# A change to a kernel

A Trainium2 kernel in Tile. Each change is traced through the code before it is run; then its result is given, and at the end why.

## The inputs

The reference program's inputs, by name, type and shape:

~~~text
x: float32 [16, 256, 320]
ctx_2048: float32 [16, 256, 512]
fside_S_0: float32 [256]
L0_xattn_Wq: float32 [320, 320]
L0_xattn_Wk: float32 [512, 320]
L0_xattn_Wv: float32 [512, 320]
L0_xattn_Wk_ip: float32 [512, 320]
L0_xattn_Wv_ip: float32 [512, 320]
L0_xattn_Wout: float32 [320, 320]
L0_xattn_bout: float32 [320]
L1_xattn_W_q: float32 [320, 320]
L1_xattn_W_k: float32 [512, 320]
L1_xattn_W_v: float32 [512, 320]
L1_xattn_W_k_ip: float32 [512, 320]
L1_xattn_W_v_ip: float32 [512, 320]
L1_xattn_W_out: float32 [320, 320]
L1_xattn_b_out: float32 [320]
~~~

## The kernel

This version passes the check below. Parts that the changes do not touch are left out, as marked.

~~~python
# ... lines 1 to 4 stand in the diff
from concourse import mybir
from concourse.masks import make_identity
# ... lines 7 to 13 stand in the diff
PSUM = bass.MemoryType.PSUM
DRAM = bass.MemoryType.DRAM
B = 16
S = 256
H = 20
HP = 24
D = 16
CP = 384
E = 512
T0 = 77
NIP = 4
BI = B * NIP
T1 = S - NIP
DUP = S // 2 - NIP
SCALE = 0.25
EPS2 = 1e-24
NG = H // 4
# ... lines 31 to 45 stand in the diff
    tc: tile.TileContext,
    xT_d: bass.AP,
    cT_d: bass.AP,
# ... lines 49 to 70 left out
):
    nc = tc.nc
    f = lambda ap: ap.bitcast(F32)
# ... lines 74 to 96 stand in the diff
    def buf(tag, shape, dtype=F32, bufs=1, name=None):
        if tag in ("wB", "wD", "vr"):
            return sb.tile(shape, dtype, tag=tag, name=name or tag, bufs=bufs)
        size = 1
        for d in shape[1:]:
            size *= d
        if tag not in slots:
            slots[tag] = [0, dtype] + [const_tile([128, max(size, words.get(tag, 0))], f"{tag}_{i}", dtype) for i in range(bufs)]
        n, kind, *ring = slots[tag]
        assert kind == dtype and len(ring) == bufs, tag
        slots[tag][0] += 1
        t = ring[n % bufs][: shape[0], :size]
        names = "abcd"[: len(shape) - 1]
        if len(names) > 1:
            t = t.rearrange(f"p ({' '.join(names)}) -> p {' '.join(names)}", **dict(zip(names, shape[1:])))
        return t
    def const_tile(shape, tag, dtype=F32):
        return const.tile(shape, dtype, tag=tag, name=tag)
    kd = [dram.tile([B // 2, 3, CP, 2, S], F32, name="kd0"), dram.tile([B, 3, CP, 1, S], F32, name="kd1")]
    vipd = dram.tile([BI, CP], F32, name="vipd")
    x1d = dram.tile([B, CP, S], F32, name="x1d")
# ... lines 118 to 121 left out
    tmask = const_tile([128, 7], "tmask")
# ... lines 123 to 126 left out
    def weights(w_d, tag, half=None):
        rows, n = w_d.shape
        kt = rows // 128
# ... lines 130 to 157 left out
    def prod(out, lhs, rhs, kt):
        terms = [(k, a, b) for k in range(kt) for a, b in ((0, 0), (0, 1), (1, 0))]
        first = last = None
        for i, (k, a, b) in enumerate(terms):
            last = mm(out, lhs(a, k), rhs(b, k), start=i == 0, stop=i == len(terms) - 1)
            first = first or last
        return first, last
    def context(b, n):
        tiles = []
        for k in range(0, 4, 3 - n):
            raw = buf("raw", [128, 512], bufs=SIZES["RAW"], name="craw")
            src = cT_d[:, b * S : (b + n) * S].rearrange("(k p) t -> p k t", p=128)
# ... lines 170 to 179 left out
    qs = [const_tile([128, 4, S], f"qs{i}", FR) for i in range(SIZES["NR"])]
    ks = [const_tile([128, 4, S], f"ks{i}", FR) for i in range(SIZES["NR"])]
# ... lines 182 to 189 left out
    V0W, V1W = 17, 21
    vr = [buf("vr", [128, 3, H * V0W + 16], bufs=2) for i in range(2)]
    vcols = lambda v, w: v[:, :, : H * w].rearrange("p t (h e) -> p t h e", e=w)
    for v in vr:
        nc.gpsimd.memset(v, 0.0)
        for t in range(2):
            nc.vector.tensor_scalar_add(
                vcols(v, V0W)[:, t, :, 16], vcols(v, V0W)[:, t, :, 16], tmask[:, t : t + 1]
            )
        nc.vector.memset(vcols(v, V0W)[:, 2, :, 16], 1.0)
    wq = [weights(wq0_d, "wE", tmask[:, 3:4])]
    wv0 = weights(wv0_d, "wC")
    wvi0 = weights_by_row(wvi0_d, 320)
    wo = [weights(wo0_d, "wF", tmask[:, 4:5])]
    mk = const_tile([128, 8], "mk")
    dma(mk, mk_d)
    bo = const_tile([128, 2, 3], "bo")
    dma(bo[:, 0, :], bo0_d)
# ... lines 208 to 214 stand in the diff
    rn = const_tile([128, BI], "rn")
    cipn = buf("raw", [128, 512], bufs=SIZES["RAW"], name="cipn")[:BI]
    dma(cipn, cip_d)
    sq = buf("raw", [128, 512], bufs=SIZES["RAW"], name="sq")[:BI]
    nc.vector.tensor_mul(sq, cipn, cipn)
    nrm = buf("mx", [128, 1], bufs=2, name="nrm")[:BI]
    nc.vector.tensor_reduce(nrm, sq, axis=AX.X, op=ALU.add)
    nc.scalar.activation(nrm, nrm, AF.Sqrt)
    nc.vector.tensor_scalar_max(nrm, nrm, 1e-12)
    nc.vector.reciprocal(nrm, nrm)
# ... lines 225 to 231 stand in the diff
    bmask = const_tile([128, CP], "bmask")
    dma(bmask, bmask_d)
    kmask = const_tile([128, 3, 32], "kmask")
    dma(kmask, kmask_d.rearrange("(m p) c -> p m c", p=128))
    def keys_out(d, m, kst):
        rows = slice(m * 128, (m + 1) * 128)
        for r, s in ((slice(0, 2), 0), (slice(2, 3), 1)):
            n = r.stop - r.start
            dma(
                d[r, rows].rearrange("r p b t -> p r (b t)"),
# ... lines 242 to 249 stand in the diff
        for m in range(3):
# ... lines 251 to 269 stand in the diff
            )
# ... lines 271 to 281 stand in the diff
        nc.scalar.activation(M[:, 0, T0:], src, AF.Copy, scale=0.5)
        nc.vector.scalar_tensor_tensor(M[:, 1, T0:], src, 0.5, f(M[:, 0, T0:]), op0=ALU.mult, op1=ALU.subtract)
        yield 1300
# ... lines 285 to 301 stand in the diff
        w1["k"] = weights(wk1_d, "wA")
        yield 100
        w1["v"] = weights(wv1_d, "wC")
        yield 100
        wvi1 = weights_by_column(wvi1_d)
# ... lines 307 to 313 stand in the diff
        ind1 = buf("ind", [2, 2, S], FR)
        nc.scalar.activation(ind1, ident[:2, :2].unsqueeze(2).to_broadcast([2, 2, S]), AF.Copy, scale=-1.0)
        w1["ind"] = ind1
        dma(vipd, vip)
        for i in range(2):
            v = buf("wD", [128, 2, 640], bufs=2, name="v1t")
            nc.gpsimd.memset(v, 0.0)
            nc.vector.memset(vcols(v, V1W)[:, 0, :, 16], 1.0)
            nc.vector.tensor_scalar_add(vcols(v, V1W)[:, 1, :, 16], vcols(v, V1W)[:, 1, :, 16], tmask[:, 2:3])
# ... lines 323 to 380 stand in the diff
                nc.vector.tensor_mul(vc[:, 0, :, 17:21], ip, rnb)
                nc.scalar.copy(G[:, 0, :], g[:, 0:128])
                nc.scalar.copy(G[:, 1, 4:], g[:, 128:T1])
                nc.vector.tensor_sub(G[:, 4, :], g[:, 0:128], f(G[:, 0, :]))
            else:
                tm = tmask[:, 2:3]
                nc.vector.scalar_tensor_tensor(vc[:, 1, :, 17:21], ip, tm, rnb, op0=ALU.mult, op1=ALU.mult)
                nc.scalar.activation(G[:, 2, :], g[:, 0:128], AF.Copy, scale=tm)
                nc.scalar.activation(G[:, 3, 4:], g[:, 128:T1], AF.Copy, scale=tm)
                nc.vector.scalar_tensor_tensor(
                    G[:, 5, :], g[:, 0:128], tm, f(G[:, 2, :]), op0=ALU.mult, op1=ALU.subtract
                )
                nc.vector.tensor_scalar_mul(G[:, 5, :], f(G[:, 5, :]), 2.0)
                nc.vector.scalar_tensor_tensor(
                    G[:, 6, 4:], g[:, 128:T1], tm, f(G[:, 3, 4:]), op0=ALU.mult, op1=ALU.subtract
                )
# ... lines 397 to 403 stand in the diff
                kb[:, s],
                f(kip[:, s, :, 4 * b : 4 * b + 4]).unsqueeze(2).to_broadcast([128, 3, 32, NIP]),
                kmask.unsqueeze(3).to_broadcast([128, 3, 32, NIP]),
            )
        return kb.rearrange("p s m c n -> p s m (c n)")
    def blocks1(b):
        vb = buf("vb", [128, CP])
# ... lines 411 to 418 stand in the diff
            hl[:, 2], f(hl[:, 2]), neg, src[:, 2], op0=ALU.mult, op1=ALU.add
        )
        return hl
# ... lines 422 to 428 stand in the diff
            yield 900
    def queries(l, a):
        qh = buf("q", [128, 2, 3, S], FR)
        def evac(m, pp):
            nc.scalar.copy(qh[:, 0, m], pp)
            nc.vector.tensor_sub(qh[:, 1, m], pp, f(qh[:, 0, m]))
        yield from project(l, wq[l], a, evac)
        qd = dram.tile([3, CP, S], F32, tag=f"qd{l}", name=f"qd{l}", bufs=2)
        for r, s in ((0, 0), (1, 1), (2, 0)):
            dma(qd[r].rearrange("(m p) t -> p m t", p=128), qh[:, s])
# ... lines 439 to 460 stand in the diff
                    both = kt[:, k].rearrange("p s n -> p (s n)")
                    mm(sf[:, : 2 * NT], qt(h), both, start=k + h == 0, stop=k + h == 3)
            sp = buf("sp", [128, T0], bufs=2)
            nc.scalar.copy(sp, sf[:, NT : NT + T0])
            nc.vector.tensor_add(sp, sp, sf[:, :T0])
            mx = buf("mx", [128, 1], bufs=2)
            nc.vector.tensor_reduce(mx, sp, axis=AX.X, op=ALU.max)
            nc.vector.tensor_scalar_mul(mx, mx, -SCALE)
            tp = buf("tp", [128, T0], bufs=2)
            zs = buf("zs", [128, 1], bufs=2)
            nc.scalar.activation(tp, sp, AF.Exp, bias=mx, scale=SCALE, accum_out=zs)
            nc.vector.reciprocal(zs, zs)
# ... lines 473 to 479 stand in the diff
        nc.scalar.copy(tph[:, 0], tpp[:T0, :S])
# ... lines 481 to 539 stand in the diff
        nc.scalar.copy(mt, mp[:8, :S])
# ... lines 541 to 600 stand in the diff
        nc.vector.reciprocal(rz, nt[:, :, :, 16])
        nc.vector.tensor_mul(rz[:, 1], rz[:, 1], mk)
        tmp = buf("tmp", [128, 2, 8, 16], bufs=2)
        nc.vector.tensor_mul(tmp, nt[:, :, :, 0:16], rz.unsqueeze(3).to_broadcast([128, 2, 8, 16]))
# ... lines 605 to 620 stand in the diff
                y[:, m], pp, bo[:, l, m : m + 1], resid[:, m], op0=ALU.add, op1=ALU.add
# ... lines 622 to 698 stand in the diff
        rz = buf("rz", [128, 2, 8], bufs=2)[:, 0]
        nc.vector.reciprocal(rz, na[:, :, 16])
        nc.vector.tensor_mul(
            hn[:, g // 2, :, g % 2], na[:, :, 0:16], rz.unsqueeze(2).to_broadcast([128, 8, 16])
# ... lines 703 to 831 stand in the diff
    "wq1", "wk1", "wki1", "wv1", "wvi1", "wo1", "bo1",
    "ind0", "tmask", "bmask", "kmask",
]
def _layout(np, inputs):
    a = {k: np.asarray(v) for k, v in inputs.items()}
    x, c = a["x"], a["ctx_2048"]
    def cols_dh(w):
        w = w.reshape(w.shape[0], H, D).transpose(0, 2, 1)
        return np.pad(w, ((0, 0), (0, 0), (0, HP - H))).reshape(w.shape[0], CP)
    def twice(w, axis):
        return np.concatenate([w, np.take(w, range(256, 320), axis)], axis)
# ... lines 843 to 850 left out
    o = {
# ... lines 852 to 855 left out
        "mk": np.tile(a["fside_S_0"].reshape(8, 32).T, (4, 1)),
# ... lines 857 to 879 left out
def kernel(**inputs):
# ... lines 881 to 885 left out
    for name, a in zip(_ORDER, _layout(_np, inputs)):
        arrays[f"in_{name}_dram"] = a
        args.append(nc.dram_tensor(f"in_{name}_dram", a.shape, F32, kind="ExternalInput").ap())
    args.append(nc.dram_tensor("out_0_dram", (B, CP, S), F32, kind="ExternalOutput").ap())
# ... lines 890 to 894 left out
~~~

## The check

Each version is built for the chip and then run in the instruction-level simulator with its race detector on. The run must end, and the outputs must be finite and agree with the reference within bounds. A version can fail by a data race, a semaphore race, a deadlock, NaN or inf, wrong values, a read of memory that it has not written, or a refusal by the build. The simulator fills memory that was never written with NaN and refuses most reads of bytes that still belong to an earlier tile. Tile gives a tile its slot at its first write; tiles of one tag take their slots in the order in which the code first writes them, while other ready work may be reordered; a deadlock over slots is found when the kernel is built. The race detector takes semaphore waits and drains, with what follows from them, as order. Queue order serves between TensorE's matmuls and transposes, except in the row-tile case below; on another engine it does not order a compute instruction's write after an earlier compute instruction's read, whatever the distance. It also counts as data races, when nothing orders them, two engines on one PSUM bank and 32-partition quadrant, reads included; two matmuls from different row tiles of one tiling mode into one bank and quadrant; and two Pool instructions in which different Q7 cores both read or both write the same 16 partitions, the cores being counted from each operand's start partition. A wait on an engine's compute instruction covers its earlier compute instructions. Most reads of SBUF or PSUM bytes last written under another tensor's name are refused, padding included.

## Change 1, to the kernel above

~~~diff
--- before.py
+++ after.py
@@ -1,4 +1,3 @@
-import heapq
 from contextlib import ExitStack
 import concourse.bass as bass
 import concourse.tile as tile
@@ -7,7 +6,6 @@
 from concourse._compat import with_exitstack
 F32 = mybir.dt.float32
 FR = mybir.dt.float32r
-I32 = mybir.dt.int32
 AF = mybir.ActivationFunctionType
 ALU = mybir.AluOpType
 AX = mybir.AxisListType
@@ -31,15 +29,11 @@
 KS0 = 127
 KS1 = 50
 XROW = 48
-SPANS = dict(
-    k0=(-1.591, -1.107), m0t=(-0.704, -0.489), v0=(-1.092, -0.493), o0=(-1.428, -0.546), m0=(-0.199, -0.009),
-    h0=(0, 1.06), c0=(0.191, 0.732), w1=(-1.253, -1.219), w2=(-0.65, -0.64), w3=(-0.127, 0.246),
-    w4=(1.408, 1.454), k1=(-1.027, -0.632), t1=(-0.428, -0.053), n1=(0.198, 0.787), o1=(-1.002, -0.387),
-    m1=(-0.456, -0.267), h1=(0.03, 1.195), c1=(0.223, 0.634),
-)
-SIZES = dict(RAW=3, KST=2, NP=4, VP=1, NR=3, LAG=0.498, GAP=1936, CTA=2, CTB=2, WB=4, HL=2, NP1=4, M=2)
-BANKS = {"Y": 1, "T": 2, "P": 1, "G": 1, "I": 1}
-TAGS = {"F": "Y", "Y": "Y", "H": "G", "G0": "G", "G1": "I", "M0": "I", "M1": "P"}
+SIZES = dict(RAW=3, KST=2, NP=4, NR=3, CTA=2, CTB=2, WB=4, M=2)
+NS = B * NG
+RATE = (3900, 3500)
+PINNED = {mybir.EngineType.PE}
+BANKS = {"T": 2, "P": 1, "X": 3}
 @with_exitstack
 def xattn2(
     ctx: ExitStack,
@@ -74,23 +68,12 @@
     mm = nc.tensor.matmul
     def dma(out, in_):
         nc.sync.dma_start(*(f(ap) if ap.dtype == FR else ap for ap in (out, in_)))
-    def after(late, early):
-        tc.add_manual_dep(
-            late.ins,
-            early.ins.name,
-            mybir.DependencyInfo(mybir.DependencyClass.NoSync, mybir.DependencyReason.DATA),
-            reason="order in a bank",
-        )
     const = ctx.enter_context(tc.tile_pool(name="const", bufs=1))
     dram = ctx.enter_context(tc.tile_pool(name="dram", bufs=1, space=DRAM))
     ps = ctx.enter_context(tc.tile_pool(name="ps", bufs=2, space=PSUM))
     sb = ctx.enter_context(tc.tile_pool(name="sb", bufs=2))
-    turn = {}
-    def bank(use):
-        tags = TAGS.get(use, use)
-        n = turn[use] = turn.get(use, -1) + 1
-        t = tags[n % len(tags)]
-        return ps.tile([128, 512], F32, tag=t, name=use, bufs=BANKS[t])
+    def bank(tag="X"):
+        return ps.tile([128, 512], F32, tag=tag, name=tag, bufs=BANKS[tag])
     def scores():
         return ps.tile([128, 1024], F32, tag="S", name="S", bufs=1).rearrange("p (h t) -> p h t", h=4)
     words, slots = {"ctb": 1024, "cta": 1024, "raw": 512, "kb": 768, "si": 256, "mt": S, "mx": 1}, {}
@@ -208,7 +191,9 @@
     dma(bo[:, 1, :], bo1_d)
     zone = const_tile([128, 32], "zone")
     nc.vector.memset(zone, 0.0)
-    nc.vector.memset(zone[:, 21:22], 4.0)
+    nc.vector.memset(zone[:, 21:22], 1.0)
+    mhalf = const_tile([128, NG * 8], "mhalf")
+    nc.vector.memset(mhalf, -0.5)
     pip = const_tile([128, 8, 32], "pip")
     nc.gpsimd.memset(pip, 0.0)
     hsn = const_tile([128, 3, 8, 2, 16], "hsn")
@@ -225,7 +210,7 @@
     dg = buf("raw", [128, 512], bufs=SIZES["RAW"], name="dg")[:BI]
     nc.vector.memset(dg[:, BI : BI + 128], 1.0)
     nc.vector.tensor_scalar_mul(dg[:, :BI], ident[:BI, :BI], nrm)
-    rp = bank("G1")
+    rp = bank()
     mm(rp[:, :BI], dg[:, BI : BI + 128], dg[:, :BI], start=True, stop=True)
     nc.vector.tensor_copy(rn, rp[:, :BI])
     kip = const_tile([128, 2, 3, BI], "kip", FR)
@@ -242,8 +227,6 @@
                 kst[:, s].rearrange("p b t -> p (b t)").unsqueeze(1).to_broadcast([128, n, kst.shape[2] * S]),
             )
     def keys0(c):
-        if c:
-            get("v0", 2 * c - 1), get("m0t", 2 * c - 1)
         if c not in ct0:
             ct0[c] = context(2 * c, 2)
         ct = ct0[c]
@@ -251,19 +234,16 @@
             ms = slice(m * 128, (m + 1) * 128)
             kst = buf("kst", [128, 2, 2, S], FR, bufs=SIZES["KST"])
             for w, lo, hi, a, z in ((wk0, 0, 96, 0, T0), (wki0, T0 - 1, S, T0, S)):
-                kp = bank("F")[:, : 2 * (hi - lo)].rearrange("p (b t) -> p b t", b=2)
+                kp = bank()[:, : 2 * (hi - lo)].rearrange("p (b t) -> p b t", b=2)
                 prod(kp, lambda s, k: w(s, k, ms), lambda s, k: ct(s, k)[:, :, lo:hi], 4)
                 halves(kst[:, 0, :, a:z], kst[:, 1, :, a:z], kp[:, :, a - lo : z - lo])
                 yield 2000
             keys_out(kd[0][c], m, kst)
     def values0_(b):
-        get("k0", b // 2)
-        if b >= 2:
-            get("h0", b - 2)
         ct, i = ct0[b // 2], b % 2
         V = vr[b % 2]
         for t, w, lo, sc in ((0, wv0, 0, tmask[:, 0:1]), (1, wvi0, 0, tmask[:, 1:2]), (2, wvi0, 128, 1.0)):
-            vp = bank("F")[:, :320]
+            vp = bank()[:, :320]
             prod(vp, lambda s, k: ct(s, k)[:, i, lo : lo + 128], lambda s, k: w(s, k), 4)
             nc.scalar.activation(
                 vcols(V, V0W)[:, t, :, 0:16], vp.rearrange("p (h d) -> p h d", d=D), AF.Copy, scale=sc
@@ -271,11 +251,10 @@
             yield 1600
         return V
     def tokens0(b):
-        get("k0", b // 2)
         ct, i = ct0[b // 2], b % 2
         M = buf("M", [T0, 2, S], FR, bufs=SIZES["M"])
         nc.gpsimd.memset(f(M[:, :, :T0]), 0.0)
-        gp = bank("F")
+        gp = bank()
         lo = 64
         prod(gp[:T0, : S - lo], lambda s, k: ct(s, k)[:, i, :T0], lambda s, k: ct(s, k)[:, i, lo:S], 4)
         src = gp[:T0, T0 - lo : S - lo]
@@ -285,17 +264,13 @@
         return M
     w1, v1t, gmt = {}, [], []
     def weights1():
-        for c in range(B // 2):
-            get("k0", c)
-        for b in range(B):
-            get("v0", b), get("m0t", b)
         cip = buf("ctb", [128, 2, 4, BI], FR, bufs=SIZES["CTB"], name="cip")
         raw = buf("raw", [128, 4, BI], bufs=SIZES["RAW"], name="cipT")
         dma(raw, cipT_d.rearrange("(k p) n -> p k n", p=128))
         halves(cip[:, 0], cip[:, 1], raw)
         wki1 = weights_by_column(wki1_d)
         for m in range(3):
-            kp = bank("F")[:, :BI]
+            kp = bank()[:, :BI]
             prod(kp, lambda s, k: wki1(s, k, slice(m * 128, m * 128 + 128)), lambda s, k: cip[:, s, k], 4)
             halves(kip[:, 0, m], kip[:, 1, m], kp)
             yield 2000
@@ -307,7 +282,7 @@
         vip = buf("raw", [128, 512], bufs=SIZES["RAW"], name="vip")[:BI, :CP]
         for m in range(3):
             ms = slice(m * 128, m * 128 + 128)
-            vp = bank("F")[:BI, :128]
+            vp = bank()[:BI, :128]
             prod(vp, lambda s, k: cip[:, s, k], lambda s, k: wvi1(s, k, ms), 4)
             nc.vector.tensor_copy(vip[:, ms], vp)
             yield 500
@@ -323,58 +298,45 @@
             v1t.append(v)
         yield 100
     def weights2():
-        for b in range(B):
-            get("o0", b)
         wq.append(weights(wq1_d, "wE", tmask[:, 3:4]))
         return
         yield
     def weights4():
-        for b in range(B):
-            get("c0", b)
         wo.append(weights(wo1_d, "wF", tmask[:, 4:5]))
         return
         yield
     def weights3():
-        for b in range(B):
-            get("h0", b)
-        for i in range(2):
-            gm = buf("vr", [128, 3 * (H * V0W + 16)], FR, bufs=2, name="gm")
-            gm = gm[:, : 7 * 128].rearrange("p (g n) -> p g n", n=128)
-            nc.gpsimd.memset(f(gm), 0.0)
-            gmt.append(gm)
+        gm = buf("vr", [128, 3 * (H * V0W + 16)], FR, bufs=2, name="gm")
+        gm = gm[:, : 7 * 128].rearrange("p (g n) -> p g n", n=128)
+        nc.gpsimd.memset(f(gm), 0.0)
+        gmt.append(gm)
         return
         yield
     ct1 = {}
     def keys1(b):
-        get("w1")
-        if b:
-            get("t1", b - 1)
         ct = ct1[b] = context(b, 1)
         for m in range(3):
             ms = slice(m * 128, (m + 1) * 128)
             kst = buf("kst", [128, 2, 2, S], FR, bufs=SIZES["KST"]).rearrange("p s b t -> p (s b t)")
             kst = kst[:, : 2 * S].rearrange("p (s b t) -> p s b t", s=2, b=1)
-            kp = bank("H")[:, :T1]
+            kp = bank()[:, :T1]
             prod(kp, lambda s, k: w1["k"](s, k, ms), lambda s, k: ct(s, k)[:, :T1], 4)
             halves(kst[:, 0, 0, :T1], kst[:, 1, 0, :T1], kp)
             nc.gpsimd.tensor_copy(kst[:, :, 0, T1:], f(kip[:, :, m, 4 * b : 4 * b + 4]))
             keys_out(kd[1][b], m, kst)
             yield 1700
     def tokens1(b):
-        get("k1", b), get("w3")
-        if b >= 2:
-            get("h1", b - 2)
         ct = ct1[b]
         V, G = v1t[b % 2], gmt[b % 2]
         vc = vcols(V, V1W)
         for t, lo, sc in ((0, 0, 1.0), (1, DUP, tmask[:, 2:3])):
-            vp = bank("H")[:, :320]
+            vp = bank()[:, :320]
             prod(vp, lambda s, k: ct(s, k)[:, lo : lo + 128], w1["v"], 4)
             nc.scalar.activation(vc[:, t, :, 0:16], vp.rearrange("p (h d) -> p h d", d=D), AF.Copy, scale=sc)
             yield 1600
         rnb = rn[:, 4 * b : 4 * b + 4].unsqueeze(1).to_broadcast([128, H, NIP])
         for t, lo in ((0, 0), (1, DUP)):
-            g = bank("H")[:, :S]
+            g = bank()[:, :S]
             prod(g, lambda s, k: ct(s, k)[:, lo : lo + 128], ct, 4)
             ip = g[:, T1:S].unsqueeze(1).to_broadcast([128, H, NIP])
             if t == 0:
@@ -397,7 +359,6 @@
             yield 1500
         return V, G
     def image1(b):
-        get("w1")
         kb = buf("kb", [128, 2, 3, 32, NIP], FR)
         for s in range(2):
             nc.vector.tensor_mul(
@@ -411,8 +372,8 @@
         dma(vb, vipd[NIP * b : NIP * (b + 1)].unsqueeze(0).to_broadcast([32, NIP, CP]))
         nc.vector.tensor_mul(vb, vb, bmask)
         return vb
-    def split(src, neg, eng):
-        hl = buf("hl", [128, 5, S], FR, bufs=SIZES["HL"])
+    def split(src, neg, eng, tag):
+        hl = buf(tag, [128, 5, S], FR)
         nc.scalar.copy(hl[:, 0:3], src)
         eng.tensor_sub(hl[:, 3:5], src[:, 0:2], f(hl[:, 0:2]))
         nc.vector.scalar_tensor_tensor(
@@ -422,7 +383,7 @@
     def project(l, w, a, evac):
         terms = [(s, k, t) for k in range(2) for s, t in ((0, k), (0, 3 + k), (1, k))] + [(0, 2, 2), (1, 2, 2)]
         for m in range(3):
-            pp = bank(f"G{l}")[:, :S]
+            pp = bank()[:, :S]
             for i, (s, k, t) in enumerate(terms):
                 mm(pp, w(s, k, slice(m * 128, (m + 1) * 128)), a[:, t], start=i == 0, stop=i == len(terms) - 1)
             evac(m, pp)
@@ -439,22 +400,24 @@
         return qh, qd
     def stack_rows(d):
         return d.rearrange("r (d h) t -> (r d) h t", h=HP)
-    def load_x(b):
-        x = buf("x", [128, 3, S], bufs=2)
-        dma(x, xT_d[b].rearrange("(k p) t -> p k t", p=128))
+    def load(src, tag):
+        x = buf(tag, [128, 3, S])
+        dma(x, src.rearrange("(k p) t -> p k t", p=128))
         return x
-    def before0(b, x):
-        xs = split(x, tmask[:, 5:6], nc.gpsimd)
-        qh, qd = yield from queries(0, xs)
+    def queries0(b):
+        x = load(xT_d[b], "xq")
+        xs = split(x, tmask[:, 5:6], nc.gpsimd, "hq")
+        return (yield from queries(0, xs))
+    def semantic0(b):
+        qh, qd = get("q0", b)
         NT = 96
-        get("k0", b // 2)
         kt = buf("kb", [128, 3, 2, NT], FR, name="kt")
         for s, r in ((0, 0), (1, 2)):
             dma(kt[:, :, s], kd[0][b // 2, r].rearrange("(m p) b t -> p m b t", p=128)[:, :, b % 2, :NT])
         mh = get("m0t", b)
         tps = []
         for t in range(2):
-            sf = bank("G0")
+            sf = bank()
             for k in range(3):
                 qt = lambda h: qh[:, h, k, t * 128 : (t + 1) * 128]
                 for h in range(2):
@@ -473,7 +436,7 @@
             nc.vector.tensor_scalar_mul(tp, tp, zs)
             tps.append(tp)
             yield 1000
-        tpp = bank("G0")
+        tpp = bank()
         for t in range(2):
             nc.tensor.transpose(tpp[:T0, t * 128 : (t + 1) * 128], tps[t], ident)
         tph = buf("tph", [T0, 2, S], FR, bufs=2)
@@ -481,59 +444,52 @@
         nc.vector.tensor_sub(tph[:, 1], tpp[:T0, :S], f(tph[:, 0]))
         yield 500
         rs = buf("rs", [128, 2, S], bufs=2)
-        rp = bank("G0").rearrange("p (t q) -> p t q", t=2)
-        prev = None
+        rp = bank().rearrange("p (t q) -> p t q", t=2)
         for t in range(2):
-            a = mm(rp[:, t], mh[:, 0, t * 128 : (t + 1) * 128], tph[:, 1], start=True, stop=False)
-            if prev is not None:
-                after(a, prev)
-            prev = mm(rp[:, t], mh[:, 1, t * 128 : (t + 1) * 128], tph[:, 0], start=False, stop=True)
+            mm(rp[:, t], mh[:, 0, t * 128 : (t + 1) * 128], tph[:, 1], start=True, stop=False)
+            mm(rp[:, t], mh[:, 1, t * 128 : (t + 1) * 128], tph[:, 0], start=False, stop=True)
         nc.scalar.activation(rs, rp, AF.Exp, scale=SCALE)
         yield 500
         return qd, tph, rs, mh
-    def stacks0(b, g, qd):
-        i = b * NG + g
-        if i >= SIZES["NR"]:
-            passed(0, *divmod(i - SIZES["NR"], NG))
-        get("k0", b // 2)
-        Q, K = qs[i % SIZES["NR"]], ks[i % SIZES["NR"]]
+    QK, P, W, R = {}, {}, {}, {}
+    def stacks0(k):
+        b, g = divmod(k, NG)
+        Q, K = QK[k] = qs[k % SIZES["NR"]], ks[k % SIZES["NR"]]
+        qd, (_, tph, _, mh) = get("q0", b)[1], get("s0", b)
         hs = slice(4 * g, 4 * g + 4)
+        dma(K[0:XROW], stack_rows(kd[0][b // 2][:, :, b % 2])[:, hs])
         dma(Q[0:XROW], stack_rows(qd)[:, hs])
-        dma(K[0:XROW], stack_rows(kd[0][b // 2][:, :, b % 2])[:, hs])
-        return Q, K
-    def stacks1(b, g, qd):
-        i, n = b * NG + g, 2 * SIZES["NR"]
-        if i >= n:
-            passed(1, *divmod(i - n, NG))
-        else:
-            passed(0, B - 1, NG - 1)
+        if g < SIZES["NR"]:
+            dma(Q[XROW : XROW + T0], tph[:, 0:1].to_broadcast([T0, 4, S]))
+            dma(K[XROW : XROW + T0, :, T0:], mh[:, 0:1, T0:].to_broadcast([T0, 4, S - T0]))
+    def stacks1(k):
+        b, g = divmod(k - NS, NG)
+        n = 2 * SIZES["NR"]
+        i = ((NS - SIZES["NR"]) % SIZES["NR"]) * 2 + (k - NS) % n
+        Q, K = QK[k] = [x[i // 2 % SIZES["NR"]][:, 2 * (i % 2) : 2 * (i % 2) + 2] for x in (qs, ks)]
         get("k1", b)
-        k = i % n
-        Q, K = (x[k // 2][:, 2 * (k % 2) : 2 * (k % 2) + 2] for x in (qs, ks))
+        qd = get("o1", b)[0]
         for u in range(2):
             rows = slice(64 * u, 64 * u + XROW)
             hs = slice(4 * g + u, 4 * g + u + 3, 2)
-            if i < n:
+            if k - NS < n:
                 dma(K[64 * u + XROW : 64 * u + KS1], w1["ind"])
+            dma(K[rows], stack_rows(kd[1][b][:, :, 0])[:, hs])
             dma(Q[rows], stack_rows(qd)[:, hs])
-            dma(K[rows], stack_rows(kd[1][b][:, :, 0])[:, hs])
-        return Q, K
-    def maxima0(b, g, qd, tph, _, mh):
-        Q, K = stacks0(b, g, qd)
-        if g < SIZES["NR"]:
-            dma(Q[XROW : XROW + T0], tph[:, 0:1].to_broadcast([T0, 4, S]))
-            dma(K[XROW : XROW + T0, :, T0:], mh[:, 0:1, T0:].to_broadcast([T0, 4, S - T0]))
-        mn = buf("mn", [128, 2, 2, 4], FR, bufs=2)
-        for t in range(2):
-            sp = scores()
-            for h in range(4):
-                mm(
-                    sp[:, h], Q[: XROW + T0, h, t * 128 : (t + 1) * 128], K[: XROW + T0, h], start=True, stop=True
-                )
-            nc.vector.tensor_reduce(mn[:, t, 0], sp[:, :, :T0], axis=AX.X, op=ALU.max)
-            nc.vector.tensor_reduce(mn[:, t, 1], sp[:, :, T0:], axis=AX.X, op=ALU.max)
-            yield 460
-        mp = bank("M0")
+    maxes = {}
+    def score0(k, t):
+        Q, K = QK[k]
+        if t == 0:
+            maxes[k] = buf("mn", [128, 2, 2, 4], FR, bufs=2)
+        mn = maxes[k]
+        sp = scores()
+        for h in range(4):
+            mm(sp[:, h], Q[: XROW + T0, h, t * 128 : (t + 1) * 128], K[: XROW + T0, h], start=True, stop=True)
+        nc.vector.tensor_reduce(mn[:, t, 0], sp[:, :, :T0], axis=AX.X, op=ALU.max)
+        nc.vector.tensor_reduce(mn[:, t, 1], sp[:, :, T0:], axis=AX.X, op=ALU.max)
+    def maxima0(k):
+        Q, mn = QK[k][0], maxes[k]
+        mp = bank()
         for t in range(2):
             mm(mp[:8, t * 128 : (t + 1) * 128], mn[:, t].rearrange("p a h -> p (a h)"), ident_r, start=True, stop=True)
         mt = buf("mt", [8, S], FR, bufs=2)
@@ -541,60 +497,52 @@
         mdr = dram.tile([2, 4, S], F32, tag="mdr", name="mdr", bufs=3)
         dma(mdr.rearrange("a h t -> (a h) t"), mt)
         dma(Q[XROW + T0 : KS0], mdr)
-        yield 200
-        return Q, K
-    def heads0(b):
-        rs = get("o0", b)[2]
-        if b:
-            get("h0", b - 1)
-        P = {}
-        for g in range(NG + 1):
-            if g < NG:
-                Q, K = get("m0", b, g)
-                for p in range(2):
-                    P[2 * g + p] = buf("P", [128, 2, 2, S], bufs=SIZES["NP"])
-            for t in range(2):
-                if g < NG:
-                    st = [bank("T").rearrange("p (h t) -> p h t", h=2) for p in range(2)]
-                    for p in range(2):
-                        for j in range(2):
-                            mm(st[p][:, j], K[:KS0, 2 * p + j, t * 128 : (t + 1) * 128], Q[:KS0, 2 * p + j], start=True, stop=True)
-                    for p in range(2):
-                        pt = P[2 * g + p][:, t]
-                        nc.scalar.activation(pt, st[p], AF.Exp, scale=SCALE)
-                        nc.gpsimd.tensor_mul(pt, pt, rs[:, t : t + 1].to_broadcast([128, 2, S]))
-                    yield 460
-                    if t == 1:
-                        results["scored", 0, b, g] = True
-                if t == 0 and g > 0:
-                    pv = bank("P")
-                    v = get("v0", b)
-                    first = values0(b, g - 1, pv, v, P, 0)
-                    second = values0(b, g - 1, pv, v, P, 1)
-                    for s in range(4):
-                        after(second[s], first[s])
-                    values0(b, g - 1, pv, v, P, 2)
-                    yield 1500
-                    settle0(b, g - 1, pv)
-    def values0(b, g, pv, v, P, vt):
+    def turned0(k, t):
+        rs = get("s0", k // NG)[2]
+        Q, K = QK[k]
+        for p in range(2):
+            if t == 0:
+                P[k, p] = buf("P", [128, 2, 2, S], bufs=SIZES["NP"])
+        st = [bank("T").rearrange("p (h t) -> p h t", h=2) for p in range(2)]
+        for p in range(2):
+            for j in range(2):
+                mm(st[p][:, j], K[:KS0, 2 * p + j, t * 128 : (t + 1) * 128], Q[:KS0, 2 * p + j], start=True, stop=True)
+        for p in range(2):
+            pt = P[k, p][:, t]
+            nc.scalar.activation(pt, st[p], AF.Exp, scale=SCALE)
+            nc.gpsimd.tensor_mul(pt, pt, rs[:, t : t + 1].to_broadcast([128, 2, S]))
+    def attend0(k):
+        b, g = divmod(k, NG)
+        v, pv = get("v0", b), bank("P")
+        for vt in range(3):
+            values0(k, pv, v, vt)
+        settle0(b, g, pv)
+    def slot0(k):
+        yield lambda: turned0(k, 0)
+        yield 0.25
+        yield lambda: ahead(k + 2, 0)
+        yield 0.5
+        yield lambda: turned0(k, 1)
+        yield lambda: stacks(k + 3)
+        yield 0.75
+        yield lambda: ahead(k + 2, 1)
+        if k > 0:
+            yield lambda: attend0(k - 1)
+        yield 1.0
+        yield lambda: maxima(k + 2)
+    def values0(k, pv, v, vt):
         t, o = ((0, 0), (0, S), (1, S))[vt]
-        return [
+        for s in range(4):
+            h = V0W * (4 * (k % NG) + s)
             mm(
                 pv[32 * s : 32 * s + 32, o : o + S],
-                v[:, vt, V0W * (4 * g + s) : V0W * (4 * g + s) + 32],
-                P[2 * g + s // 2][:, t, s % 2],
+                v[:, vt, h : h + 32],
+                P[k, s // 2][:, t, s % 2],
                 start=vt < 2,
                 stop=vt != 1,
             )
-            for s in range(4)
-        ]
-    def room(l, b):
-        n = l * B + b - 1
-        while n >= 0 and ("gathered", *divmod(n, B)) not in results:
-            step((f"c{n // B}", n % B))
-        return hsn
     def settle0(b, g, pv):
-        hn = room(0, b)
+        hn = hsn
         nt = buf("nt", [128, 2, 8, 32], bufs=2)
         nc.vector.transpose(nt.rearrange("p a f c -> p (a f c)"), pv)
         rz = buf("rz", [128, 2, 8], bufs=2)
@@ -605,16 +553,17 @@
         nc.gpsimd.tensor_add(hn[:, g // 2, :, g % 2], tmp[:, 0], tmp[:, 1])
         if g == NG - 1:
             nc.gpsimd.tensor_copy(hn[:, 2, :, 1], hn[:, 2, :, 0])
+            gather(0, b)
     def gather(l, b):
         hT = buf("hT", [128, 3, S])
         for p in range(3):
             nc.vector.transpose(hT[:, p], hsn[:, p].rearrange("p f r d -> p (f r d)"))
-        results["gathered", l, b] = True
+        results["gathered", l, b] = hT
         return hT
     def finish(l, hT, resid, extra=None):
         if extra is not None:
             yield from extra(hT)
-        hh = split(hT, tmask[:, 6:7], nc.vector)
+        hh = split(hT, tmask[:, 6:7], nc.vector, "ho")
         y = resid
         def evac(m, pp):
             nc.vector.scalar_tensor_tensor(
@@ -622,77 +571,95 @@
             )
         yield from project(l, wo[l], hh, evac)
         return y
-    def maxima1(b, g, qd):
-        Q, K = stacks1(b, g, qd)
-        mn = buf("mn", [128, 2, 2, 4], FR, bufs=2)[:, :, 0]
-        for t in range(2):
+    def both1(k, t):
+        a = k + 2 < 2 * NS and QK[k + 2]
+        c = NS <= k < 2 * NS and QK[k]
+        if a:
+            if t == 0:
+                maxes[k + 2] = buf("mn", [128, 2, 2, 4], FR, bufs=2)[:, :, 0]
             sp = scores()
+        if c:
+            st = [bank("T").rearrange("p (h t) -> p h t", h=2) for u in range(2)]
+            lo = (0, DUP)[t]
+            for j in range(2):
+                for u in range(2):
+                    rows = slice(64 * u, 64 * u + KS1)
+                    mm(st[u][:, j], c[1][rows, j, lo : lo + 128], c[0][rows, j], start=True, stop=True)
+        if a:
             for j in range(2):
                 for u in range(2):
                     rows = slice(64 * u, 64 * u + XROW)
-                    mm(sp[:, 2 * u + j], Q[rows, j, t * 128 : (t + 1) * 128], K[rows, j], start=True, stop=True)
-            nc.vector.tensor_reduce(mn[:, t], sp[:, :, :T1], axis=AX.X, op=ALU.max)
-            yield 460
-        mp = bank("M1")
+                    mm(sp[:, 2 * u + j], a[0][rows, j, t * 128 : (t + 1) * 128], a[1][rows, j], start=True, stop=True)
+            nc.vector.tensor_reduce(maxes[k + 2][:, t], sp[:, :, :T1], axis=AX.X, op=ALU.max)
+        if c:
+            for u in range(2):
+                if t == 0:
+                    P[k, u] = buf("P", [128, 2, 2, S], bufs=SIZES["NP"])
+                nc.scalar.activation(P[k, u][:, t], st[u], AF.Exp, scale=SCALE)
+    def maxima1(k):
+        Q, mn = QK[k][0], maxes[k]
+        mp = bank()
         for t in range(2):
             mm(mp[:4, t * 128 : (t + 1) * 128], mn[:, t], ident_r, start=True, stop=True)
         mt = buf("mt", [8, S], FR, bufs=2)[:4].unsqueeze(1)
         nc.scalar.copy(mt[:, 0], mp[:4, :S])
         for u in range(2):
             dma(Q[64 * u + XROW : 64 * u + KS1], mt[2 * u : 2 * u + 2].to_broadcast([2, 2, S]))
-        yield 200
-        return Q, K
-    def heads1(b):
-        (v, gm), nt = get("t1", b), get("n1", b)
-        get(*(("h1", b - 1) if b else ("h0", B - 1)))
-        P, W, R = {}, {}, {}
-        blocks = (((0, 0), (2, 1), (4, 0), (5, 1)), ((1, 0), (3, 1), (6, 1)))
-        for g in range(NG + 1):
-            if g < NG:
-                Q, K = get("m1", b, g)
-                for u in range(2):
-                    P[2 * g + u] = buf("P", [128, 2, 2, S], bufs=SIZES["NP"])
-            for t in range(2):
-                if g < NG:
-                    st = [bank("T").rearrange("p (h t) -> p h t", h=2) for u in range(2)]
-                    lo = (0, DUP)[t]
-                    for j in range(2):
-                        for u in range(2):
-                            rows = slice(64 * u, 64 * u + KS1)
-                            mm(st[u][:, j], K[rows, j, lo : lo + 128], Q[rows, j], start=True, stop=True)
-                    for u in range(2):
-                        nc.scalar.activation(P[2 * g + u][:, t], st[u], AF.Exp, scale=SCALE)
-                    yield 460
-                    if t == 1:
-                        results["scored", 1, b, g] = True
-                if g > 0:
-                    i = 2 * (g - 1) + t
-                    for n in range(2):
-                        yp = bank("Y").rearrange("p (h t) -> p h t", h=2)
-                        for k, (gb, kt) in enumerate(blocks[n]):
-                            mm(yp, gm[:, gb], R[i][:, kt], start=k == 0, stop=k == len(blocks[n]) - 1)
-                        nc.vector.tensor_mul(W[i][:, n], yp, W[i][:, n])
-                        yield 800
-                    nc.gpsimd.tensor_add(W[i][:, 0], W[i][:, 0], W[i][:, 1])
-            if g < NG:
-                for i in (2 * g, 2 * g + 1):
-                    R[i] = buf("ctb", [128, 2, 2, S], FR, bufs=SIZES["CTB"], name="ph")
-                    W[i] = buf("wB", [128, 2, 2, S], bufs=SIZES["WB"], name="wt")
-                    nc.scalar.activation(R[i], P[i], AF.Copy, scale=0.5)
-                    nc.gpsimd.tensor_sub(W[i], P[i], f(R[i]))
-            if g > 0:
-                pv = bank("P")
-                for n in range(2):
-                    for s in range(4):
-                        h = 4 * (g - 1) + s
-                        mm(pv[32 * s : 32 * s + 32, :S], v[:, n, V1W * h : V1W * h + 32], P[2 * (g - 1) + s % 2][:, n, s // 2], start=n == 0, stop=False)
-                yield 1000
-                settle1(b, g - 1, pv, W, nt)
-                yield 500
-    def settle1(b, g, pv, W, nt):
-        hn = room(1, b)
-        for s in range(4):
-            mm(pv[32 * s : 32 * s + 32, :S], zone, W[2 * g + s % 2][:, 0, s // 2], start=False, stop=True)
+    def rounded1(k, u):
+        R[k, u] = buf("ctb", [128, 2, 2, S], FR, bufs=SIZES["CTB"], name="ph")
+        W[k, u] = buf("wB", [128, 2, 2, S], bufs=SIZES["WB"], name="wt")
+        nc.scalar.activation(R[k, u], P[k, u], AF.Copy, scale=0.5)
+        nc.gpsimd.tensor_sub(W[k, u], P[k, u], f(R[k, u]))
+    blocks = (((0, 0), (2, 1), (4, 0), (5, 1)), ((1, 0), (3, 1), (6, 1)))
+    def norm1(k, u, n):
+        gm = get("t1", k // NG - B)[1]
+        yp = bank().rearrange("p (h t) -> p h t", h=2)
+        for i, (gb, kt) in enumerate(blocks[n]):
+            mm(yp, gm[:, gb], R[k, u][:, kt], start=i == 0, stop=i == len(blocks[n]) - 1)
+        nc.vector.tensor_mul(W[k, u][:, n], yp, W[k, u][:, n])
+    def attend1(k):
+        b, g = divmod(k - NS, NG)
+        v, pv = get("t1", b)[0], bank("P")
+        for n in range(2):
+            for s in range(4):
+                h = V1W * (4 * g + s)
+                mm(pv[32 * s : 32 * s + 32, :S], v[:, n, h : h + 32], P[k, s % 2][:, n, s // 2], start=n == 0, stop=False)
+        for n in range(2):
+            for s in range(4):
+                mm(pv[32 * s : 32 * s + 32, :S], zone, W[k, s % 2][:, n, s // 2], start=False, stop=n == 1)
+        settle1(b, g, pv)
+    def slot1(k):
+        last = k - 1 if k > NS else None
+        mine = k < 2 * NS
+        yield lambda: both1(k, 0)
+        if last:
+            yield lambda: norm1(last, 0, 0)
+        yield 0.33
+        if last:
+            yield lambda: norm1(last, 0, 1)
+        yield lambda: both1(k, 1)
+        if mine:
+            yield lambda: rounded1(k, 0)
+        yield lambda: stacks(k + 3)
+        if last:
+            yield lambda: norm1(last, 1, 0)
+        yield 0.67
+        if last:
+            yield lambda: norm1(last, 1, 1)
+        if mine:
+            yield lambda: rounded1(k, 1)
+        yield lambda: maxima(k + 2)
+        yield 1.0
+        if last:
+            yield lambda: attend1(last)
+        elif k == NS:
+            yield lambda: attend0(k - 1)
+    norms = {}
+    def settle1(b, g, pv):
+        hn = hsn
+        if g == 0:
+            norms[b] = buf("n1", [128, NG, 8, 6], bufs=2)
+        nt = norms[b]
         na = buf("nt", [128, 2, 8, 32], bufs=2, name="na")[:, 0]
         nc.vector.transpose(na.rearrange("p f c -> p (f c)"), pv[:, :S])
         nc.gpsimd.tensor_copy(nt[:, g], na[:, :, 16:22])
@@ -703,129 +670,136 @@
         )
         if g == NG - 1:
             nc.gpsimd.tensor_copy(hn[:, 2, :, 1], hn[:, 2, :, 0])
-    def close1(b, nt, si):
-        get("h1", b), get("w4")
+            gather(1, b)
+    def close1(b):
+        nt, si = norms[b], get("o1", b)[1]
+        hT, pool = results["gathered", 1, b], nc.gpsimd
         small = lambda n, t: buf(t, [128, NG, 8] + ([n] if n > 1 else []))
         u = small(1, "u")
-        nc.vector.tensor_mul(u, nt[:, :, :, 0], nt[:, :, :, 0])
-        nc.vector.scalar_tensor_tensor(u, u, EPS2, nt[:, :, :, 5], op0=ALU.mult, op1=ALU.max)
+        pool.tensor_mul(u, nt[:, :, :, 0], nt[:, :, :, 0])
+        nc.vector.scalar_tensor_tensor(u, u, EPS2 / 4, nt[:, :, :, 5], op0=ALU.mult, op1=ALU.max)
         r = small(1, "r")
-        nc.vector.tensor_single_scalar(r.bitcast(I32), u.bitcast(I32), 1, op=ALU.logical_shift_right)
-        nc.vector.tensor_scalar(
-            r.bitcast(I32), r.bitcast(I32), -1.0, float(0x5F3759DF), op0=ALU.mult, op1=ALU.add
-        )
-        w = small(1, "w")
-        for n in range(4):
-            nc.vector.tensor_mul(w, r, r)
-            nc.vector.scalar_tensor_tensor(w, w, -0.5, u, op0=ALU.mult, op1=ALU.mult)
-            nc.vector.scalar_tensor_tensor(r, w, 1.5, r, op0=ALU.add, op1=ALU.mult)
+        pool.tensor_tensor(r, u, mhalf.rearrange("p (f s) -> p f s", f=NG), op=ALU.pow)
         b4 = lambda t: t.unsqueeze(3).to_broadcast([128, NG, 8, NIP])
         a = small(NIP, "a")
-        nc.vector.tensor_mul(a, nt[:, :, :, 1:5], b4(r))
-        nc.vector.tensor_scalar_mul(a, a, 2.0)
+        pool.tensor_mul(a, nt[:, :, :, 1:5], b4(r))
         by_group = lambda t: t[:, :, : NG * NIP].rearrange("p f (g n) -> p g f n", n=NIP)
-        nc.vector.tensor_add(a, a, by_group(si))
+        pool.tensor_add(a, a, by_group(si))
         m4 = small(1, "m4")
         nc.vector.tensor_reduce(m4, a, axis=AX.X, op=ALU.max)
-        nc.vector.tensor_sub(a, a, b4(m4))
+        pool.tensor_sub(a, a, b4(m4))
         nc.scalar.activation(a, a, AF.Exp, scale=SCALE)
         z4 = small(1, "z4")
         nc.vector.tensor_reduce(z4, a, axis=AX.X, op=ALU.add)
         nc.vector.reciprocal(z4, z4)
-        nc.vector.tensor_mul(z4, z4, mk.unsqueeze(1).to_broadcast([128, NG, 8]))
+        pool.tensor_mul(z4, z4, mk.unsqueeze(1).to_broadcast([128, NG, 8]))
         pi = pip
-        nc.vector.tensor_mul(by_group(pi), a, b4(z4))
+        pool.tensor_mul(by_group(pi), a, b4(z4))
         pT = buf("pT", [128, S])
         nc.vector.transpose(pT, pi.rearrange("p f c -> p (f c)"))
         bd = blocks1(b)
-        hT = gather(1, b)
-        yield SIZES["GAP"]
+        yield 0
         def extra(hT):
             for p in range(3):
-                ip = bank("G1")[:, :S]
+                ip = bank()[:, :S]
                 mm(ip, bd[:, p * 128 : (p + 1) * 128], pT, start=True, stop=True)
                 nc.vector.tensor_add(hT[:, p], hT[:, p], ip)
                 yield 430
-        x = buf("x", [128, 3, S], bufs=2)
-        dma(x, x1d[b].rearrange("(k p) t -> p k t", p=128))
-        y = yield from finish(1, hT, x, extra)
+        y = yield from finish(1, hT, load(x1d[b], "xc"), extra)
         dma(out_d[b].rearrange("(k p) t -> p k t", p=128), y)
-    def open0(b):
-        return (yield from before0(b, load_x(b)))
     def close0(b):
-        get("h0", b)
-        x1 = yield from finish(0, gather(0, b), load_x(b))
+        x1 = yield from finish(0, results["gathered", 0, b], load(xT_d[b], "xc"))
         dma(x1d[b].rearrange("(k p) t -> p k t", p=128), x1)
     def open1(b):
-        get("w2"), get("c0", b)
-        x1 = buf("x", [128, 3, S], bufs=2)
-        dma(x1, x1d[b].rearrange("(k p) t -> p k t", p=128))
-        xs = split(x1, tmask[:, 5:6], nc.gpsimd)
+        xs = split(load(x1d[b], "xq"), tmask[:, 5:6], nc.gpsimd, "hq")
         qh, qd = yield from queries(1, xs)
         kb = image1(b)
-        sp = bank("G1")[:, :S]
+        sp = bank()[:, :S]
         prod(sp, lambda s, k: kb[:, s, k], lambda s, k: qh[:, s, k], 3)
         si = buf("si", [128, 8, 32], bufs=3)
         nc.vector.transpose(si.rearrange("p f c -> p (f c)"), sp)
         yield 1000
         return qd, si
-    def norms1(b):
-        return buf("n1", [128, NG, 8, 6], bufs=2)
-        yield
-    results, tasks, waiting = {}, {}, []
-    def task(key, start, end, cost, make):
-        tasks[key] = make
-        waiting.append((start, len(waiting), (end - start) / cost, key))
+    results, tasks = {}, {}
+    def task(key, due, make, *needs, at=-99.0):
+        tasks[key] = [due, make, needs, at]
+    def ready(key, now):
+        _, _, needs, at = tasks[key]
+        return at <= now and all(n in results for n in needs)
     def step(key):
-        make = tasks[key]
-        if callable(make):
-            tasks[key] = make = make()
+        t = tasks[key]
+        if callable(t[1]):
+            for n in t[2]:
+                get(*n)
+            t[1] = t[1]()
         try:
-            return next(make)
+            return next(t[1])
         except StopIteration as e:
             results[key] = e.value
-            return None
+            del tasks[key]
+            return 0
     def get(*key):
         while key not in results:
             step(key)
         return results[key]
-    def passed(l, b, g):
-        while ("scored", l, b, g) not in results:
-            step((f"h{l}", b))
-    def span(key, at, name, cost, make):
-        lo, hi = SPANS[name]
-        task(key, at + lo, at + hi, cost, make)
     for c in range(B // 2):
-        span(("k0", c), 2 * c, "k0", 12000, lambda c=c: keys0(c))
-    span(("w1",), B, "w1", 8000, weights1)
-    span(("w2",), B, "w2", 1, weights2)
-    span(("w3",), B, "w3", 1, weights3)
-    span(("w4",), B, "w4", 1, weights4)
+        task(("k0", c), 10 * c - 5, lambda c=c: keys0(c), *(((("v0", 2 * c - 1), ("m0t", 2 * c - 1))) if c else ()))
     for b in range(B):
-        span(("m0t", b), b, "m0t", 1300, lambda b=b: tokens0(b))
-        span(("v0", b), b, "v0", 4800, lambda b=b: values0_(b))
-        span(("o0", b), b, "o0", 6000, lambda b=b: open0(b))
-        span(("h0", b), b, "h0", 14300, lambda b=b: heads0(b))
-        span(("c0", b), b + 1, "c0", 2700, lambda b=b: close0(b))
-        t = B + SIZES["LAG"] + b
-        span(("k1", b), t, "k1", 5100, lambda b=b: keys1(b))
-        span(("t1", b), t, "t1", 6200, lambda b=b: tokens1(b))
-        span(("n1", b), t, "n1", 1, lambda b=b: norms1(b))
-        span(("o1", b), t, "o1", 3700, lambda b=b: open1(b))
-        span(("h1", b), t, "h1", 26000, lambda b=b: heads1(b))
-        span(("c1", b), t + 1, "c1", 5100 + SIZES["GAP"], lambda b=b: close1(b, get("n1", b), get("o1", b)[1]))
-        for g in range(NG):
-            u = 0.2 * g
-            span(("m0", b, g), b + u, "m0", 1150, lambda b=b, g=g: maxima0(b, g, *get("o0", b)))
-            span(("m1", b, g), t + u, "m1", 1150, lambda b=b, g=g: maxima1(b, g, get("o1", b)[0]))
-    heapq.heapify(waiting)
-    while waiting:
-        at, n, rate, key = heapq.heappop(waiting)
-        if key in results:
-            continue
-        cost = step(key)
-        if cost is not None:
-            heapq.heappush(waiting, (at + cost * rate, n, rate, key))
+        task(("m0t", b), 5 * b - 4, lambda b=b: tokens0(b), ("k0", b // 2))
+        task(("v0", b), 5 * b + 0.6, lambda b=b: values0_(b), ("k0", b // 2), at=5 * b - 4)
+        task(("q0", b), 5 * b - 5, lambda b=b: queries0(b), *([("s0", b - 1)] if b else []))
+        task(("s0", b), 5 * b - 3, lambda b=b: semantic0(b), ("q0", b), ("m0t", b))
+        task(("c0", b), 5 * b + 9, lambda b=b: close0(b), ("gathered", 0, b), at=5 * b + 6.2)
+        n = NS + 5 * b
+        before = [("k0", c) for c in range(B // 2)] + [(x, c) for c in range(B) for x in ("v0", "m0t")]
+        task(("k1", b), n - 3.5, lambda b=b: keys1(b), ("w1",), *([("t1", b - 1)] if b else []))
+        task(("t1", b), n + 0.6, lambda b=b: tokens1(b), ("k1", b), ("w3", b % 2), at=n - 4)
+        task(("o1", b), n - 3.5, lambda b=b: open1(b), ("w1",), ("w2",), ("c0", b), *([("o1", b - 1)] if b else []))
+        task(("c1", b), n + 9, lambda b=b: close1(b), ("gathered", 1, b), ("w4",), at=n + 5.9)
+    task(("w1",), NS - 5, weights1, *before)
+    task(("w2",), NS - 5, weights2, ("q0", B - 1))
+    for i in range(2):
+        task(("w3", i), NS + 0.5, weights3, at=NS - 4 + 5 * i)
+    task(("w4",), NS + 10, weights4, ("c0", B - 1))
+    spent = [0.0]
+    def fill(now, share):
+        spent[0] = max(spent[0] - share * RATE[now >= NS], -RATE[0])
+        while True:
+            left = [k for k in tasks if ready(k, now)]
+            if not left:
+                break
+            key = min(left, key=lambda k: tasks[k][0])
+            if spent[0] >= 0 and tasks[key][0] > now:
+                break
+            spent[0] += step(key)
+    def stacks(k):
+        if 0 <= k < 2 * NS:
+            (stacks0 if k < NS else stacks1)(k)
+    def ahead(k, t):
+        if k < NS:
+            score0(k, t)
+        else:
+            both1(k - 2, t)
+    def maxima(k):
+        if k < 2 * NS:
+            (maxima0 if k < NS else maxima1)(k)
+    with tc.manual_schedule(engines=PINNED):
+        for k in (0, 1, 2):
+            stacks(k)
+        for k in (0, 1):
+            for t in range(2):
+                score0(k, t)
+            maxima0(k)
+        for k in range(2 * NS + 1):
+            done = 0.0
+            for part in (slot0 if k < NS else slot1)(k):
+                if callable(part):
+                    part()
+                else:
+                    fill(k + part, part - done)
+                    done = part
+        for key in sorted(tasks, key=lambda k: tasks[k][0]):
+            get(*key)
 _ORDER = [
     "xT", "cT", "cip", "cipT", "mk",
     "wq0", "wk0", "wki0", "wv0", "wvi0", "wo0", "bo0",
~~~

### Trace

1. The diff, in order.
- Imports: `heapq` and `I32` go.
- Constants: `SPANS`, `TAGS` go. `BANKS` becomes T 2, P 1, X 3. `NS`, `RATE`, `PINNED` are new.
- `after` and the turn table go; `bank()` gives tag X.
- `zone` column 21 goes from 4.0 to 1.0; `mhalf` [128, 40] holds -0.5.
- `keys0` to `tokens1`: the leading `get` calls go and banks become X; `weights3` makes one `gm` per call.
- `split` and `load` use rings `hq`, `ho`, `xq`, `xc`, one buffer each.
- `before0` becomes `queries0` and `semantic0`; stacks, scores, maxima and heads become functions of k.
- `attend0`, `attend1`, `both1`, `norm1`, `rounded1`, `slot0`, `slot1` are new.
- `gather` runs inside `settle`; `close1` moves work to Pool and uses `ALU.pow`.
- The scheduler becomes `task`, `fill`, and a `manual_schedule` that pins PE.

2. PSUM space. S is [128, 1024] fp32, two banks. With T 2, P 1, X 3 the sum is 8 of 8 banks. Each X tile is requested, written and evacuated with no `yield` between, and the `get` calls come before the request (`v, pv = get("v0", b), bank("P")`). No X tile stays open across another's first write.

3. Does dropping `after` break accumulation? In `values0`, vt=0 writes columns 0..255 with start, vt=1 columns 256..511 with start, vt=2 adds to the latter. The Trainium skill's PSUM page says a start clears the bits of the whole bank in the quadrants written, not data. vt=0 is complete by then, and vt=2 follows in a pinned PE queue. In `attend1`, only n=0 starts, once per quadrant; the value and zone matmuls add. Closed by program order on PE.

4. Row tiles in `both1`. u=0 uses rows 0.., u=1 rows 64... `st[u]` are separate T banks. `sp[:, 2 * u + j]` puts u=0 in columns 0..511 and u=1 in 512..1023, so different banks. No two row tiles share a bank.

5. Q/K ring. Layer 0: `stacks(k + 3)` follows `turned0(k, 1)`, the last reader of ring k%3. At the turn, i = ((80-3)%3)*2 + m = 4 + m. k=80 takes ring 2 in slot 77, just left by 77; k=82 takes ring 0 in slot 79, left by 78; k=84 takes ring 1 in slot 81, left by 79. k=86 reuses k=80's half in slot 83. `w1["ind"]` is written for the first six. Both halves of every ring get their rows.

6. Index edges. `ahead(80, t)` in slot 78 calls `both1(78, t)`: a = QK[80], set by slot 77; c is False; `maxes[80]` is set at t=0. Slot 80 has `last` None and runs `attend0(79)`. Slot 160: a and c are False, `last` = 159. `both1(k, 1)` finishes P before `rounded1`. R (`ctb`, two buffers): `norm1(last, 0, ·)` precedes `rounded1(k, 0)`, `norm1(last, 1, ·)` precedes `rounded1(k, 1)`. P has four buffers and W four, and `attend1(k)` is in slot k+1, before k+2 reuses them.

7. `hT` has one buffer: can the next gather overwrite it early? `c0(b)` is due at 5b+9 and `fill` forces due work; the next gather is in slot 5b+10 after 0.75. For layer 1, `c1(0)` is due 89 but needs `w4`, due 90: the fill at 90.33 forces `w4`, then `c1(0)`; `gather(1, 1)` follows the fill at 91. `c0(15)` is finished by slot 84, before `gather(1, 0)` in slot 85. The last close runs in the final loop.

8. Can early filling overrun other rings? Layer 1 cost per batch is about 5100 + 6200 + 3700 + 4000 = 19000 against 17500 of rate; layer 0 about 20500 against 19500. `spent` therefore tends to stay at or above zero and work runs at its due time. `si` (three): `o1(3)` is due 91.5, later than `w4` and `c1(0)`. `M` (two): `m0t(3)` needs `k0(1)`, which needs `v0(1)`; about 19300 of earlier-due work stands before `k0(1)`, beyond the roughly 18500 supplied by slot 4.75, when `stacks0(7)` has read M of batch 1. `q`: `q0(b)` needs `s0(b-1)`, and `s0(15)`, due 72, runs before `o1(0)`.

9. V ring of layer 1: `t1(b + 2)` has `at` = n+6, and slot n+5 fills at now = n+6 before `attend1(n+4)` reads `v1t[b % 2]`. Would it run there? Its due is n+10.6, and it needs `k1(b + 2)`, due n+6.5. It needs a surplus of several thousand that step 8 does not give. The window exists, but the budget keeps it shut.

10. Same window for `w3`: `("w3", 1)` has `at` = 81 and due 80.5, so the fill at 81.0 in slot 80 does run it before `attend0(79)`, which still reads `vr[1]`. Here `gm` is a pool tile (`tag in ("wB", "wD", "vr")`), so its memset waits for the release of the old tile, which covers all accessors, `attend0(79)` included. Is that a cycle? `attend0(79)` needs P of slot 79, `v0(15)` and the P bank, none behind `gm`. PE users of the second `gm` come in slot 86; `t1(1)`, due 85.6, is not run in that fill. Other ready Pool work may pass the waiting memset. No cycle.

11. Removed `get` calls. `task` needs carry most of them: `k0` on `v0`, `m0t`; `w1` on all of `k0`, `v0`, `m0t`; `w2` on `q0(15)`; `w4` on `c0(15)`. `v0(b)` has `at` 5b-4, so `v0(b+2)` starts at 5b+6, after `attend0(5b+4)` in slot 5b+5, which there precedes the fill. `("gathered", ...)` is no task, but only `ready` closes or late `get`s reach it: `o1(15)` wants `c0(15)` around slot 151.

12. Values in `close1`. Before: column 5 was 4S, a = 2·ip/sqrt(4S). Now column 5 is S and a = ip/sqrt(S), with `EPS2 / 4` matching. Both n halves of W go through `zone`, replacing the Pool add. u is positive through the max, so the power stays finite.

13. Pool operands. `u`, `r`, `a`, `z4`, `nt`, `mhalf` and `si` are all SBUF, and start at partition 0, so each core meets its own 16 partitions. `mhalf` is written at set-up as 40 = 5·8 columns. Whether Pool takes `ALU.pow` in a two-tensor op the Trainium skill does not say; shape and dtype are ordinary fp32.

14. SBUF growth: `xq` + `xc` replace two `x`, `hq` + `ho` two `hl`; `mhalf` adds 160 bytes and `w` goes. Small.

15. Weighing. No certain fault stands. The riskiest new access is the `gm` memset traced before `attend0(79)`; the pool release closes it. Left over are the `at` = n+6 window, shut by budget, and `pow` on Pool. The forecast is a pass, with wrong values or a build refusal as the likeliest alternatives.

Verdict before the run: it passes the check (chance of passing: 71 in 100).

### Result

The version passed the check.

## Why change 1 passed

A near version produced NaN or inf:

~~~text
NonfiniteError: kd0_66 has 49152 nan elements, 100%
~~~

From that version to this one:

~~~diff
--- before.py
+++ after.py
@@ -456,9 +456,9 @@
         b, g = divmod(k, NG)
         Q, K = QK[k] = qs[k % SIZES["NR"]], ks[k % SIZES["NR"]]
+        qd, (_, tph, _, mh) = get("q0", b)[1], get("s0", b)
         hs = slice(4 * g, 4 * g + 4)
         dma(K[0:XROW], stack_rows(kd[0][b // 2][:, :, b % 2])[:, hs])
-        dma(Q[0:XROW], stack_rows(get("q0", b)[1])[:, hs])
+        dma(Q[0:XROW], stack_rows(qd)[:, hs])
         if g < SIZES["NR"]:
-            _, tph, _, mh = get("s0", b)
             dma(Q[XROW : XROW + T0], tph[:, 0:1].to_broadcast([T0, 4, S]))
             dma(K[XROW : XROW + T0, :, T0:], mh[:, 0:1, T0:].to_broadcast([T0, 4, S - T0]))
@@ -468,4 +468,5 @@
         i = ((NS - SIZES["NR"]) % SIZES["NR"]) * 2 + (k - NS) % n
         Q, K = QK[k] = [x[i // 2 % SIZES["NR"]][:, 2 * (i % 2) : 2 * (i % 2) + 2] for x in (qs, ks)]
+        get("k1", b)
         qd = get("o1", b)[0]
         for u in range(2):
~~~

The most exposed place is `stacks0`: it reads DRAM tile `kd[0][b // 2]`, which only task `k0` writes, and the change removed its `get("k0", b // 2)`. Tile takes dependencies from the order in which the code issues accesses, so a read issued before the write waits for nothing.

The first `stacks(0)` stands before the slot loop, when no `fill` has run. The line `qd, (_, tph, _, mh) = get("q0", b)[1], get("s0", b)` closes the gap. `s0` needs `("m0t", b)`, which needs `("k0", b // 2)`, so `step` runs all of `keys0`, with its `keys_out` writes, before the K copy is issued. `q0` alone would not do: `q0(0)` needs no other task, so it does not reach `k0`.

The near version issued `dma(K[0:XROW], ...)` first and called `get("s0", b)` only inside `if g < SIZES["NR"]`, after that read. Its message fits: the view has 3 · 16 rows, 4 heads and 256 columns, 49152 elements, all NaN, in `kd0`. The message names no instruction; the read is likely that of `stacks(0)`. The rule, that memory never written holds NaN, is the simulator's; the placement comes from the code. In the kernel before the change, `get("k0", b // 2)` stood inside `stacks0`, and also inside `before0`, which `get("o0", b)` ran ahead of it; both gave the protection.

On a chip. No chip run of this version is shown, and a pass in the simulator leaves that open.

The trace in hindsight. The forecast was right. Step 11 came nearest: it lists `k0` on `m0t`, but never follows `s0` to the K copy in `stacks0`, the place where the near version broke; step 5 checks only ring reuse there.

Step 7 is false at "the fill at 90.33 forces `w4`". Slot 89 ends with a fill at 90.0, and `tasks[key][0] > now` is false for 90 > 90, so `w4` runs by then, followed by `c1(0)`; the conclusion on `hT` stands.

Steps 8 and 9 lean on budget estimates, and step 10 on `t1(1)` not running in one fill. The pass settles these for this schedule, and also the build's view of `pow` on Pool in step 13.

To carry over. When a scheduler rewrite replaces explicit `get` calls by task needs, check for each DRAM read, from the first prologue call on, that a `get` reaching the writing task is called before the read is issued.
